# A change to a kernel

A Trainium2 kernel in raw Bass. Each change is traced through the code before it is run; then its result is given, and at the end why.

## The inputs

The reference program's inputs, by name, type and shape:

~~~text
L0_attn_x: float32 [4, 1024, 128]
L0_attn_w_q: float32 [128, 128]
L0_attn_w_k: float32 [128, 128]
L0_attn_w_v: float32 [128, 128]
L0_ffn_wg: float32 [128, 8]
L0_ffn_W: float32 [8, 128, 128]
L0_ffn_b: float32 [8, 128]
L1_attn_Wu: float32 [128, 128]
L1_attn_bu: float32 [128]
L1_attn_Wv: float32 [128, 128]
L1_attn_bv: float32 [128]
L1_attn_W1: float32 [64, 64]
L1_attn_b1: float32 [64]
L1_attn_W2: float32 [64, 64]
L1_attn_b2: float32 [64]
L1_attn_W3: float32 [64, 128]
L1_attn_b3: float32 [128]
L1_attn_Wo: float32 [128, 128]
L1_attn_bo: float32 [128]
L1_ffn_Wg: float32 [128, 8]
L1_ffn_W1: float32 [8, 128, 256]
L1_ffn_b1: float32 [8, 256]
L1_ffn_W2: float32 [8, 256, 128]
L1_ffn_b2: float32 [8, 128]
~~~

## The kernel

This version passes the check below. Parts that the changes do not touch are left out, as marked.

~~~python
from contextlib import ExitStack
import numpy as np
import concourse.bass as bass
from concourse import mybir
F32 = mybir.dt.float32
BF16 = mybir.dt.bfloat16
I32 = mybir.dt.int32
ALU = mybir.AluOpType
ACT = mybir.ActivationFunctionType
X = mybir.AxisListType.X
P = 128
D = 128
B, L = 4, 1024
T = B * L
# ... lines 15 to 23 left out
HT = NT // 2
# ... lines 25 to 29 left out
KS = (0, 4, 2, 10, 1, 9, 5, 13)
NC = len(KS)
# ... lines 32 to 35 left out
HALF = 2
W = (B // HALF) * D
# ... lines 38 to 40 left out
def _const_columns():
    at = 0
    for name, n in (("ident", P), ("before", P), ("mask", P), ("rank", E), ("e_cap", E),
                    ("carry", E * NT), ("carry_half", E * HT), ("decay", J), ("minus_half", J), ("tile_no", TILES1H),
                    ("token", NT), ("token2", NT), ("token2b", NT)):
        CONST[name] = (at, at + n)
        at += n
    return at
NCONST = _const_columns()
def dft_matrices():
    t = np.arange(P)
    fw = np.zeros((NC, 4, P, P))
    iv = np.zeros((NC, 4, P, P))
    for c, k1 in enumerate(KS):
# ... lines 55 to 58 left out
        fw[c] = co, -si, si, co
# ... lines 60 to 64 left out
    fw[0, 0, :, :64] = np.cos(th0)
    fw[0, 1, :, 64:] = np.cos(th8)
    fw[0, 2, :, :64] = np.sin(th0)
    fw[0, 2, :, 0] = (-1.0) ** t
    fw[0, 3, :, 64:] = np.sin(th8)
# ... lines 70 to 76 left out
    lay = lambda m: np.ascontiguousarray(m.transpose(2, 0, 1, 3).reshape(P, -1), np.float32)
    return lay(fw), lay(iv)
def rope_tables():
    theta = np.float32(10000.0 ** (-2.0 * (np.arange(D // 2) - 1.0) / D))
    ang = np.arange(L, dtype=np.float32)[:, None] * theta.astype(np.float32)[None, :]
    ang = ang.astype(np.float64)
    co = np.repeat(np.cos(ang), 2, axis=1).T
    si = np.repeat(np.sin(ang), 2, axis=1).T * np.where(np.arange(D) % 2, -1.0, 1.0)[:, None]
    return np.ascontiguousarray(np.stack([co, si], 1).reshape(P, -1), np.float32)
def position_table():
    pos = np.arange(L, dtype=np.float32)[:, None]
    div = np.exp(np.arange(0, FO, 2, dtype=np.float32) * np.float32(-(np.log(np.float32(10000.0)) / np.float32(FO))),
                 dtype=np.float64).astype(np.float32)
    ang = (pos * div.astype(np.float32)).astype(np.float32).astype(np.float64)
    pe = np.zeros((L, FO), np.float32)
    pe[:, 0::2] = np.sin(ang)
    pe[:, 1::2] = np.cos(ang)
    return np.ascontiguousarray(pe.T)
def constants():
    c = np.zeros((P, NCONST), np.float32)
    p = np.arange(P)
    put = lambda name, v: c.__setitem__((slice(None), slice(*CONST[name])), np.broadcast_to(v, (P, CONST[name][1] - CONST[name][0])))
    put("ident", np.eye(P))
    put("before", (p[:, None] < p[None, :]))
    put("mask", np.where(p[None, :] > p[:, None], -1e38, 0.0))
    e = np.arange(E)
    put("rank", E - e)
    put("e_cap", e * CAP)
    put("carry", np.tile(np.arange(NT) > 0, E))
    put("carry_half", np.tile(np.arange(HT) > 0, E))
    t = np.arange(L, dtype=np.float32).reshape(J, P).T
    put("decay", 0.5 * np.exp(np.float32(-0.01) * t))
    put("minus_half", -0.5)
    put("tile_no", np.arange(TILES1H))
    token = np.arange(T).reshape(NT, P).T
    c = c.view(np.int32)
    for name, v in (("token", token), ("token2", 2 * token), ("token2b", 2 * token + 1)):
        c[:, slice(*CONST[name])] = v
    return c.view(np.float32)
R0_REL, R0_OH, R0_CUM = 2, 6, 11
R1_AT, R1_STEPS = 15, 30
R1_REL, R1_M2, R1_OH, R1_CUM = 2, 7, 12, 18
def routing_step(h, step):
    return R1_AT + R1_STEPS * h + step
RAD_F = 22
N_L1W = E + 4
FILT_AT = (0, 2)
FILT_RADIX_AT, FILT_DFT_AT = 6, 9
SPLIT_AT = 12
TOKENS_AT = (23, 24, 29)
GATES_AT = (23, 24, 29)
NORM_AT = {22: [(0, 0), (0, 1)], 23: [(1, 0), (1, 1)], 28: [(2, 0), (2, 1)]}
COUNTS_AT = 25
PARTS = (slice(0, 96), slice(32, 64), slice(64, 96), slice(64, 96))
MOE0_FROM = 9
GROUP = CAP // P
ADD_BEFORE_MAX = {22: (8, 16), 27: (20, 24), 29: (24, 28), 31: (28, 30)}
ADD_BEHIND_ROW = {21: (0, 8), 26: (16, 20)}
ROUTING_BEFORE_MAX = {26: R1_STEPS}
ROUTING_BEHIND_ROW = {24: 12, 25: 10}
W_RING = 6
RING_PAIRS = W_RING // 2
W_COLS = H1 + 2 + 3 * D
B1_AT, W2_AT, B2_AT = H1, H1 + 2, H1 + 2 + 2 * D
PAIRS1 = TILES1 // 2
RING = (16, 15)
LAYER_TURNS = 16 * TILES0 // RING[0]
def turn(l, n):
    return 16 * (n // RING[l] + 1) + l * LAYER_TURNS
def projections_at(n):
    at = {1: [(0, 1)]}
    for b in range(1, B):
        at[J * b - 4] = [(b, 0)]
        at[J * b - 2] = [(b, 1)]
    return at.get(n, [])
def gates_at(n):
    return n in GATES_AT
def expert0_at(n):
    return [n - MOE0_FROM] if 0 <= n - MOE0_FROM < E else []
BV_AT, BU_AT, BO_AT = 0, D, 2 * D
# ... lines 157 to 181 stand in the diff
            return [("inv", NC * h + 2 * (r - at) + u) for u in range(2)]
        k = r - BACK_AT[h]
        if 0 <= k <= 4:
            return ([("yt", 4 * h + k)] if k < 4 else []) + ([("wo", 4 * h + k - 1)] if k else [])
    return []
def two_layer_kernel(nc, x_in, cst_in, rope_in, fw_in, iv_in, pe_in, wqk_in, wvg_in, w0_in, b0_in,
                     fsmall_in, wv_in, wu_in, wg1_in, bvuo_in, wo_in,
                      w12_in, out):
    ctx = ExitStack()
    with ctx:
        def sb(name, shape, dt=F32):
            return ctx.enter_context(nc.sbuf_tensor(name, shape, dt))
        def ps(name, shape):
            return ctx.enter_context(nc.psum_tensor(name, shape, F32))
        def sem(name):
            return ctx.enter_context(nc.semaphore(name))
        slots0 = nc.dram_tensor("slots0", (SLOTS0, ROWW), F32, kind="Internal").ap()
        slots1 = nc.dram_tensor("slots1", (SLOTS1, ROWW), F32, kind="Internal").ap()
        moe0 = nc.dram_tensor("moe0", (T, D), F32, kind="Internal").ap()
        moe1 = nc.dram_tensor("moe1", (2 * T, D), F32, kind="Internal").ap()
        xres = sb("xres", [P, NT, D])
        row = sb("row", [P, NT, ROWW])
        xT = sb("xT", [P, T])
        cst = sb("cst", [P, NCONST])
        identb = sb("identb", [P, P], BF16)
        beforeb = sb("beforeb", [P, P], BF16)
        maskb = sb("maskb", [P, P], BF16)
        onesb = sb("onesb", [P, P], BF16)
        w0 = sb("w0", [P, E, D])
        bias = sb("bias", [P, NBIAS])
        biasb = sb("biasb", [P, NBIAS], BF16)
        pickb = sb("pickb", [P, P], BF16)
        w12 = sb("w12", [P, E, W_COLS])
        ring = sb("ring", [P, W_RING * W_COLS])
        wv = sb("wv", [P, D])
        wu = sb("wu", [P, D])
        wg1 = sb("wg1", [P, E])
        wo = sb("wo", [P, D])
        mats = sb("mats", [P, NC, 4, P])
        hspec = sb("hspec", [P, NC, 2, D])
        hspec0 = sb("hspec0", [P, 2, 2, D])
        pair_w = [ring[:, 2 * n * W_COLS:2 * (n + 1) * W_COLS].rearrange("p (n h) -> p n h", h=W_COLS) for n in range(RING_PAIRS)]
        stats = sb("stats", [P, NT, 6])
        mv = sb("mv", [P, NT, 2])
        rstd = sb("rstd", [P, NT])
        veps = sb("veps", [P, NT])
        nbias = veps
        xs = sb("xs", [P, UNROLL, ROWW])
        ys = sb("ys", [P, UNROLL, D])
        xsT = sb("xsT", [P, 2, 2 * P])
        tables = sb("tables", [P, 6, E, NT])
        hT = sb("hT", [P, 4, P])
        late = sb("late", [P, GROUP * P])
        ecmp = late[0:1, 0:TILES1H * E].rearrange("p (n e) -> p n e", e=E)
        xsT0 = [hT[:, :, :].rearrange("p f q -> p (f q)"), late[:, :]]
        lg = sb("lg", [P, E, NT])
        ohb = sb("ohb", [P, E, NT], BF16)
        m1 = sb("m1", [P, NT])
        m2 = sb("m2", [P, NT])
        best = sb("best", [P, NT])
        gate0 = sb("gate0", [P, NT])
        gate1 = sb("gate1", [P, NT])
        gate2 = sb("gate2", [P, NT])
        em2 = sb("em2", [P, NT])
        slot0 = sb("slot0", [P, NT], I32)
        slot1 = sb("slot1", [P, NT], I32)
        slot2 = sb("slot2", [P, NT], I32)
        cnt_i = sb("cnt_i", [P, E], I32)
        cnt_t = sb("cnt_t", [P, E], I32)
        ntile = sb("ntile", [P, E])
        ctile = sb("ctile", [P, E])
        base = sb("base", [P, E])
        ones8 = sb("ones8", [P, E])
        ecnt = sb("ecnt", [1, TILES1H])
        expert = sb("expert", [1, TILES1], I32)
        WORK = 17408
        work = sb("work", [P, WORK])
        place = [0]
        def part(n, shape=None, **kw):
            a = work[:, place[0]:place[0] + n]
# ... lines 262 to 288 left out
        vv = [part(J * W, "p (j w) -> p j w", w=W) for _ in range(HALF)]
        spec0 = part(NC * 2 * W)
# ... lines 291 to 302 left out
        row_slots = [[xs[:, m, :] for m in range(UNROLL)] + [a[:, m, :] for m in range(RING[l] - UNROLL)]
                     for l, a in enumerate((ring_rows, w0_rows))]
        S = [ps(f"psS{n}", [P, 2, 512]) for n in range(2)]
# ... lines 306 to 330 left out
        x_loaded = [sem(f"x_loaded{g}") for g in range(B)]
# ... lines 332 to 339 left out
        mats_loaded = [sem(f"mats_loaded{c}") for c in range(NC)]
# ... lines 341 to 387 left out
        xs_loaded = [sem(f"xs_loaded{m}") for m in range(RING[0])]
        sent_back = [sem(f"sent_back{m}") for m in range(RING[0])]
# ... lines 390 to 396 left out
        y0_loaded = [sem(f"y0_loaded{g}") for g in range(B)]
# ... lines 398 to 406 left out
        rad = sem("rad")
# ... lines 408 to 411 left out
        b_full = sem("b_full")
        b_free = sem("b_free")
# ... lines 414 to 452 left out
        def pt_full_at(n, c):
            return sum(use[0] == "p" for use in T_USES[:T_AT[("p", n, c)] + 1])
        def wait_emptied(eng, uses, u):
# ... lines 456 to 462 left out
            else:
                if kind == "t":
                    n += 2 * B
# ... lines 466 to 472 left out
        def wait_c_emptied(eng, *use):
# ... lines 474 to 476 left out
            if kind == "rc":
                eng.wait_ge(rt, routing_step(n - 1, R1_CUM))
            else:
                done = {"vu": uv_taken, "t": tr_free, "g": lg1_done, "fw": x_free, "inv": b_free, "yt": yt_free, "wo": wo_done}
                eng.wait_ge(done[kind], n + 1 + (2 * B if kind == "t" else 0))
# ... lines 482 to 494 left out
        def wait_sent_back(eng, l, n):
            eng.wait_ge(sent_back[n % RING[l]], turn(l, n))
        def radix_forward(eng, steps, count, v, a, pm_, ej_, uv_):
# ... lines 498 to 502 left out
            def after(step):
                eng.wait_ge(steps, step)
            p_, m_ = pm_[:, 0], pm_[:, 1]
            if count[0]:
                after(count[0])
# ... lines 508 to 511 left out
            after(s1)
# ... lines 513 to 516 left out
            after(s2)
# ... lines 518 to 521 left out
            after(s4)
# ... lines 523 to 530 left out
            after(s8)
# ... lines 532 to 535 left out
            after(s12)
            did(stt(v[:, 0:2], m_[:, 2:4], -RC, v[:, 0:2], ALU.mult, ALU.add))
            yield
            s14 = did(stt(v[:, 4:6], p_[:, 2:4], -RC, v[:, 4:6], ALU.mult, ALU.add))
            yield
            after(s10)
            did(stt(uv_[:, 0, 0], ej_[:, 1, 1], -TAU, ej_[:, 0, 1], ALU.mult, ALU.add))
            yield
            s16 = did(stt(uv_[:, 0, 1], ej_[:, 0, 1], TAU, ej_[:, 1, 1], ALU.mult, ALU.add))
            yield
            after(s14)
            did(stt(uv_[:, 1, 0], v[:, 1], -TAU, v[:, 5], ALU.mult, ALU.subtract))
            yield
            s18 = did(stt(uv_[:, 1, 1], v[:, 5], -TAU, v[:, 1], ALU.mult, ALU.add))
            yield
            after(s16)
            did(stt(a[:, 4], uv_[:, 0], TC, ej_[:, :, 0], ALU.mult, ALU.add))
            yield
            did(stt(a[:, 5], uv_[:, 0], -TC, ej_[:, :, 0], ALU.mult, ALU.add))
            yield
            after(s18)
            did(stt(a[:, 6], uv_[:, 1], TC, v[:, 0:5:4], ALU.mult, ALU.add))
            yield
            did(stt(a[:, 7], uv_[:, 1], -TC, v[:, 0:5:4], ALU.mult, ALU.add))
            yield
        block = ctx.enter_context(nc.Block())
        @block.sync
        def _(sp):
            xv = x_in.rearrange("b (j p) d -> b p j d", p=P)
            for g in range(B):
                sp.dma_start(xres[:, J * g:J * (g + 1), :], xv[g]).then_inc(x_loaded[g], 16)
                if g == 0:
                    sp.dma_start(cst[:, :], cst_in).then_inc(cst_loaded, 16)
            sp.dma_start(wvg, wvg_in).then_inc(w_a_loaded, 16)
            sp.dma_start(wqk, wqk_in).then_inc(rope_loaded, 16)
            sp.dma_start(rope, rope_in).then_inc(rope_loaded, 16)
            sp.wait_ge(fill_ready, 2)
            def fill_slots(l, dst, n):
                for i in range(0, n, 8):
                    sp.dma_start(dst[i * P:(i + 8) * P, :].rearrange("(i p) w -> p i w", p=P),
                                 xs[:, :, :]).then_inc(slots_filled[l], 16)
            fill_slots(0, slots0, TILES0)
            sp.dma_start(w0[:, :, :], w0_in).then_inc(moe0_w_loaded, 16)
            sp.dma_start(y0.rearrange("p j d -> p (j d)"), b0_in.rearrange("e d -> (e d)").partition_broadcast(P)).then_inc(moe0_w_loaded, 16)
            sp.dma_start(bias[:, :], bvuo_in.partition_broadcast(P)).then_inc(bias_loaded, 16)
            for i in range(0, NT, 8):
                sp.dma_start(moe0[i * P:(i + 8) * P, :].rearrange("(i p) w -> p i w", p=P),
                             xs[:, :, 0:D]).then_inc(moe0_filled, 16)
            sp.dma_start(mats[:, :, :, :], fw_in).then_inc(fw_loaded, 16)
            fill_slots(1, slots1, TILES1)
            def load_rows(l, src, n):
                m = n % RING[l]
                if n >= RING[l]:
                    wait_sent_back(sp, l, n - RING[l])
                sp.dma_start(row_slots[l][m], src[n * P:(n + 1) * P, :]).then_inc(xs_loaded[m], 16)
            sp.wait_ge(slots_filled[0], 16 * TILES0 // 8)
            sp.wait_ge(moe0_filled, 16 * NT // 8)
            sp.wait_ge(slots_filled[1], 16 * TILES1 // 8)
            sp.wait_ge(sent0, 16 * NT)
            for n in range(TILES0):
                if n == UNROLL:
                    sp.wait_ge(rad_f, RAD_F)
                load_rows(0, slots0, n)
                if n == RING[0] - 1:
                    for a, b in [(w12[:, e, :], w12_in[e]) for e in range(E)] + [
                            (wv[:, :], wv_in), (wu[:, :], wu_in), (wg1[:, :], wg1_in), (wo[:, :], wo_in)]:
                        sp.dma_start(a, b).then_inc(l1_w_loaded, 16)
            for m in range(RING[0]):
                sp.wait_ge(sent_back[m], LAYER_TURNS)
            for g in range(B):
                if g == B - 1:
                    sp.wait_ge(y0_used, J)
                sp.dma_start(y0_groups[g], moe0[g * L:(g + 1) * L, :].rearrange("(j p) d -> p j d", p=P)).then_inc(y0_loaded[g], 16)
            def wait_sent1(h):
                for s, n in zip(sent1, (HT // 2, HT // 2, HT)):
                    sp.wait_ge(s, 16 * n * (h + 1))
            def load_mats(c, src):
                sp.dma_start(mats[:, c, :, :], src[:, c * 4 * P:(c + 1) * 4 * P]).then_inc(mats_loaded[c], 16)
            def inverse_mats(h, c):
                sp.wait_ge(x_full, NC * h + c + 1)
                load_mats(c, iv_in)
            wait_sent1(0)
            for n in range(TILES1):
# ... lines 619 to 632 stand in the diff
                        "(i p k) d -> p i k d", p=P, k=2)).then_inc(back_a_loaded[b], 16)
            ov = out.rearrange("b (j p) d -> p (b j) d", p=P)
            for b in range(2):
                sp.wait_ge(sums_a, 2 * J * (b + 1))
                sp.dma_start(ov[:, J * b:J * (b + 1), :], xres[:, J * b:J * (b + 1), :]).then_inc(stored, 16)
            sp.wait_ge(conv_done, 2 * HALF)
            for n in range(TILES1 - RING[1], TILES1):
                wait_sent_back(sp, 1, n)
            for m in range(NT // 8):
                q = NT // 8 + m
                sp.dma_start(moe_back[m], moe1[q * 1024:(q + 1) * 1024, :].rearrange(
                    "(i p k) d -> p i k d", p=P, k=2)).then_inc(back_loaded[m], 16)
            for m in range(NT // 8):
                q = NT // 8 + m
                sp.wait_ge(out_ready, m + 1)
                sp.dma_start(ov[:, 4 * q:4 * q + 4, :], xres[:, 4 * q:4 * q + 4, :]).then_inc(stored, 16)
            sp.wait_ge(stored, 16 * (2 + NT // 8))
        @block.gpsimd
        def _(pool):
            pool.memset(xs[:, :, 0:D], 0.0).then_inc(fill_ready, 1)
            pool.memset(xs[:, :, D:ROWW].bitcast(I32), 1 << 24).then_inc(fill_ready, 1)
            pool.memset(onesb[:, :], 1.0).then_inc(ones_done, 1)
            pool.memset(ones8[:, :], 1.0).then_inc(ones_done, 1)
            pool.wait_ge(cst_loaded, 16)
            ids = row[:, :, D:ROWW].rearrange("p i w -> p (i w)").bitcast(I32)
            pool.tensor_copy(ids, col("token").bitcast(I32)).then_inc(ids_done, 1)
            def inverse_std(k, a=0, n=J):
                g = slice(J * (k % B) + a, J * (k % B) + a + n)
                pool.wait_ge(aggr_done, J * k + a + n)
                pool.tensor_scalar(veps[:, g], mv[:, g, 1], 1e-5, None, ALU.add).then_inc(veps_done, n)
                pool.wait_ge(veps_done, J * k + a + n)
                pool.tensor_tensor(rstd[:, g], veps[:, g], col("minus_half")[:, 0:n], ALU.pow).then_inc(rstd_done, n)
            n_issued = [0]
            def after_issue(apart=ISSUES_APART):
                n_issued[0] += 1
                if n_issued[0] % apart == 0:
                    pool.wait_ge(issued, n_issued[0])
            def dispatch(h, k, i):
                i += HT * h
                pool.indirect_dma_start(slots1[:, :], bass.IndirectOffsetOnAxis(ap=(slot1, slot2)[k][:, i:i + 1], axis=0),
                                        row[:, i, :], None, bounds_check=SLOTS1 - 1, oob_is_err=False,
                                        engine_sem=issued).then_inc(sent1[2 if k else i % HT // 8], 16)
                after_issue(ISSUES_APART_IN_ROUNDS if h else ISSUES_APART)
            def second_ids(h, g):
                at = slice(HT * h + 8 * g, HT * h + 8 * g + 8)
                pool.wait_ge(sent1[g], 16 * HT // 2 * (h + 1))
                pool.tensor_copy(ids[:, at], col("token2b").bitcast(I32)[:, at]).then_inc(ids_done, 1)
            def scatter_rows(dst, slots, bound, done):
                for i in range(NT):
                    pool.indirect_dma_start(dst[:, :], bass.IndirectOffsetOnAxis(ap=slots[:, i:i + 1], axis=0),
                                            row[:, i, :], None, bounds_check=bound, oob_is_err=False,
                                            engine_sem=issued).then_inc(done, 16)
                    after_issue()
            def send_back(l, n, dst, bound):
                m = n % RING[l]
                pool.wait_ge(e_ys[l], n // 2 + 1 if l else n // GROUP + 1)
                pool.wait_ge(xs_loaded[m], turn(l, n))
                pool.indirect_dma_start(
                    dst[:, :], bass.IndirectOffsetOnAxis(ap=row_slots[l][m][:, D:ROWW].bitcast(I32), axis=0),
                    ys[:, n % UNROLL, :], None, bounds_check=bound, oob_is_err=False,
                    engine_sem=issued).then_inc(sent_back[m], 16)
                after_issue(ISSUES_APART_IN_ROUNDS if l else ISSUES_APART)
            for g in range(B):
                inverse_std(g)
            pool.wait_ge(xn_done, NT)
            pool.wait_ge(ids_done, 1)
            pool.wait_ge(slots_filled[0], 16 * TILES0 // 8)
            pool.wait_ge(slot0_ready, 1)
            scatter_rows(slots0, slot0, SLOTS0 - 1, sent0)
            pool.wait_ge(moe0_filled, 16 * NT // 8)
            for k in range(TILES0):
                send_back(0, k, moe0, T - 1)
            pool.wait_ge(sent0, 16 * NT)
            pool.tensor_copy(ids, col("token2").bitcast(I32)).then_inc(ids_done, 1)
            def second_norm(g):
                tiles = slice(J * g, J * g + J)
                inverse_std(B + g)
                pool.wait_ge(rstd_done, J * (B + g + 1))
                pool.tensor_tensor(nbias[:, tiles], mv[:, tiles, 0], rstd[:, tiles], ALU.mult).then_inc(neg_done, 1)
                pool.wait_ge(neg_done, g + 1)
# ... lines 713 to 719 left out
            def norms_in_scatter(j):
                if j == NORM_IN_SCATTER[0]:
                    second_norm(2)
                if j in NORM_IN_SCATTER[1:]:
                    inverse_std(2 * B - 1, J // 2 * (NORM_IN_SCATTER.index(j) - 1), J // 2)
# ... lines 725 to 743 left out
            for j in range(SCATTER_IN_PRELUDE):
                dispatch_second(j)
            for p in range(PAIRS1):
                for n in (2 * p, 2 * p + 1):
                    send_back(1, n, moe1, 2 * T - 1)
                for j in range(SCATTER_PIECES):
                    at = SCATTER_IN_PRELUDE + SCATTER_PIECES * p + j
                    if at < 2 * HT:
                        dispatch_second(at)
        @block.scalar
        def _(act):
# ... lines 755 to 783 left out
            for g in range(B):
# ... lines 785 to 830 left out
            def take_transposed(u, bank):
                act.wait_ge(tr_full, 2 * B + u + 1)
# ... lines 833 to 889 left out
            def take_projection(u):
# ... lines 891 to 895 left out
                b, j = divmod(4 * q, J)
                o = vv[b // 2][:, j:j + 4, (b % 2) * D:(b % 2 + 1) * D] if unit < 8 else uu[:, 4 * q:4 * q + 4, :]
                act.activation(o, c_bank("vu", u).rearrange("p (t d) -> p t d", d=D), ACT.Copy).then_inc(uv_taken, 1)
            def take_inverse(v):
                act.wait_ge(b_full, v + 1)
                act.activation(spec[v // NC][:, v % NC, :, :].rearrange("p a w -> p (a w)"),
# ... lines 902 to 918 left out
            act.wait_ge(y0_used, (B - 1) * J)
            for r in range(PRELUDE, PAIRS1):
                if 0 <= r + 2 < PAIRS1:
                    copy_weights(r + 2)
                for kind, k in conv_at(r):
                    if kind == "vu":
# ... lines 925 to 930 left out
                    if kind == "rc":
# ... lines 932 to 948 left out
        def _(pe):
            def mm(o, lhsT, rhs, start=True, stop=True):
                return pe.matmul(o, lhsT, rhs, start=start, stop=stop)
            def transpose_tokens(k):
                for u in range(2):
# ... lines 954 to 956 left out
                    for q in range(4):
                        i = 4 * (n % 8) + q
                        pe.wait_ge(xn_done, NT * (k // B) + i + 1)
# ... lines 960 to 997 left out
            def filter_spectrum(u):
                pe.wait_ge(fw_loaded, 16)
                pe.wait_ge(rad_f, RAD_F)
# ... lines 1001 to 1053 left out
            def gates(g, bank):
                pe.wait_ge(l1_w_loaded, 16 * N_L1W)
                for i in range(J * g, J * g + J):
                    pe.wait_ge(tr_free, 2 * B + i // 4 + 1)
                    last = mm(bank[:, (i % J) * E:(i % J) * E + E], xT[:, i * P:(i + 1) * P], wg1[:, :])
                last.then_inc(g_full, 1)
            def expert0_rows(e):
                wait_emptied(pe, T_USES, T_AT[("x", e)])
                for t in range(GROUP):
                    k = GROUP * e + t
                    pe.wait_ge(xs_loaded[k % RING[0]], turn(0, k))
                    last = pe.transpose(t_bank("x", e)[:, t * P:(t + 1) * P], row_slots[0][k % RING[0]][:, 0:D], ident)
# ... lines 1066 to 1075 left out
            for g in range(B):
# ... lines 1077 to 1121 left out
            def project_vu(u):
                wait_c_emptied(pe, "vu", u)
                unit = VU_ORDER[u]
                o = c_bank("vu", u)
# ... lines 1126 to 1134 left out
            def forward(u):
                if u % NC == 0:
                    pe.wait_ge(rad, RAD_F * (u // NC + 1))
                pe.wait_ge(*((mats_loaded[u % NC], 32) if u >= NC else (fw_loaded, 16)))
                wait_c_emptied(pe, "fw", u)
                o = c_bank("fw", u)
                dft([o[:, 0:W], o[:, W:2 * W]], spec[u // NC][:, u % NC, :, :], u % NC, x_full)
            def inverse(v):
                hf, c = divmod(v, NC)
# ... lines 1144 to 1147 left out
                dft([o[:, 0:W], o[:, W:2 * W]], spec[hf][:, c, :, :], c, b_full)
            def transpose_y(q):
# ... lines 1150 to 1152 left out
                for t in range(4):
                    b, j = divmod(4 * q + t, J)
# ... lines 1155 to 1166 left out
            def expert_rows(p):
                if p:
                    pe.wait_ge(e_xT[1], p)
                for t in range(2):
                    n = 2 * p + t
                    pe.wait_ge(xs_loaded[n % RING[1]], turn(1, n))
                    last = pe.transpose(TP[0][:, t * P:(t + 1) * P], row_slots[1][n % RING[1]][:, 0:D], ident)
# ... lines 1174 to 1196 left out
            for r in range(PRELUDE, PAIRS1):
                if 0 <= r:
                    expert_out(r)
                for kind, k in conv_at(r):
                    if kind == "vu":
# ... lines 1202 to 1208 left out
                    if kind == "rc":
                        wait_c_emptied(pe, "rc", k)
                        routing_counts(k, c_bank("rc", k))
                    if kind == "fw":
# ... lines 1213 to 1224 left out
        def _(dve):
            tt, stt, ts = dve.tensor_tensor, dve.scalar_tensor_tensor, dve.tensor_scalar
            def norm_stats(k):
                g = k % B
                if k < B:
# ... lines 1230 to 1235 left out
            def norm_rows(k, a=0, n=J):
                g = k % B
# ... lines 1238 to 1284 left out
            def routing1(h, bank):
                rel, score, oh1, oh2 = table(REL, h), table(SCORE, h), table(OH1, h), table(OH2, h)
                at = slice(HT * h, HT * h + HT)
# ... lines 1288 to 1300 left out
                yield from inverse_sum(h, HT, gate1[:, at])
                yield from rstep(tt(gate2[:, at], em2[:, 0:HT], gate1[:, at], ALU.mult))
# ... lines 1303 to 1312 left out
                for o, onehot, m in ((slot1, oh1, m1), (slot2, oh2, m2)):
                    yield from rstep(tt(flat(rel), flat(score), flat(onehot), ALU.mult))
                    yield from rstep(dve.tensor_reduce(m[:, 0:HT], ei(rel), X, ALU.add))
                    dve.tensor_copy(o[:, at], m[:, 0:HT]).then_inc(slot1_ready, 1)
# ... lines 1317 to 1320 left out
            def take(steps, count):
                for _ in range(count):
                    next(steps, None)
# ... lines 1324 to 1326 left out
            n_rad = [0]
            def did(ins):
                ins.then_inc(rad, 1)
                n_rad[0] += 1
                return n_rad[0]
            def after(step):
                dve.wait_ge(rad, step)
            def radix_inverse(a, v):
# ... lines 1335 to 1340 left out
                after(s2)
# ... lines 1342 to 1345 left out
                after(s4)
# ... lines 1347 to 1354 left out
                after(s6)
# ... lines 1356 to 1367 left out
                after(s14)
# ... lines 1369 to 1378 left out
                after(s19)
# ... lines 1380 to 1387 left out
                after(s21)
                s24 = did(ts(m_[:, 1:4:2], m_[:, 1:4:2], RC, None, ALU.mult))
                yield
                after(s24)
# ... lines 1392 to 1399 left out
                after(s26)
                did(tt(v01_45, v01_45, ej[:, :, :], ALU.add))
                after(n_rad[0])
# ... lines 1403 to 1461 left out
            def add_experts(i):
                g, j = divmod(i, J)
                dve.wait_ge(y0_loaded[g], 16)
                dve.wait_ge(o_done, i + 1)
                stt(xres[:, i, :], y0_groups[g][:, j, :], gate0[:, i:i + 1], xres[:, i, :], ALU.mult, ALU.add).then_inc(y0_used, 1)
            def tile_stats(i):
                dve.wait_ge(y0_used, i + 1)
                dve.bn_stats(stats[:, i, :], xres[:, i, :]).then_inc(stats_done, 1)
            def tile_aggr(i):
                dve.wait_ge(stats_done, NT + i + 1)
                dve.bn_aggr(mv[:, i, :], stats[:, i, :]).then_inc(aggr_done, 1)
            def add_tiles(first, end):
                for stage in (add_experts, tile_stats, tile_aggr):
                    for i in range(first, end):
                        stage(i)
            dve.wait_ge(rope_loaded, 32)
            rotate(0, 0)
            dve.wait_ge(vg_free, 16)
            dve.wait_ge(cst_loaded, 16)
            first_layer_routing = routing0()
            take(first_layer_routing, R0_OH)
            row_max(0)
            finish(first_layer_routing)
            filter_radix = radix_forward(dve, rad_f, [0], filt_v, filt_spec, filt_pm, filt_ej, filt_uv)
            first_routing = routing1(0, o_bank("c", 1))
            for n in range(NT):
                for b, h in projections_at(n):
                    rotate(b, h)
                if n - 1 in FILT_AT:
                    filter_cubic(FILT_AT.index(n - 1))
                if n - 2 in FILT_AT:
                    filter_gelu(FILT_AT.index(n - 2))
                if n == FILT_RADIX_AT:
                    dve.wait_ge(filt_v_done, J)
                if n in ADD_BEFORE_MAX:
                    add_tiles(*ADD_BEFORE_MAX[n])
                take(first_routing, ROUTING_BEFORE_MAX.get(n, 0))
                if n + 1 < NT:
                    row_max(n + 1)
                dve.wait_ge(exp_done, n + 1)
                dve.reciprocal(rrec[:, n:n + 1], rsum[:, n:n + 1]).then_inc(rrec_done, 1)
                take_pt(n)
                if n:
                    attention_row(n - 1)
                if FILT_RADIX_AT <= n < FILT_DFT_AT:
                    for _ in range(RAD_F // (FILT_DFT_AT - FILT_RADIX_AT) + 1):
                        next(filter_radix, None)
                if 0 <= n - SPLIT_AT < 2 * len(PARTS) - 1 and (n - SPLIT_AT) % 2:
                    k = (n - SPLIT_AT + 1) // 2
                    dve.wait_ge(split_done, k)
                    tt(bias[PARTS[k], :], bias[PARTS[k], :], biasb[PARTS[k], :], ALU.subtract).then_inc(split_sub, 1)
                for e in expert0_at(n - 1):
                    dve.wait_ge(moe0_w_loaded, 32)
                    expert0_bias(e)
                if n in ADD_BEHIND_ROW:
                    add_tiles(*ADD_BEHIND_ROW[n])
                take(first_routing, ROUTING_BEHIND_ROW.get(n, 0))
                if n == NT - 1:
                    norm_rows(2 * B - 1, 0, J // 2)
                    add_tiles(NT - 2, NT - 1)
            attention_row(NT - 1)
            add_tiles(NT - 1, NT)
            norm_rows(2 * B - 1, J // 2, J // 2)
            def product(u):
                hf, c = divmod(u, NC)
                dve.wait_ge(x_full, u + 1)
                if u:
                    dve.wait_ge(y_ready, u)
                t_ = prod
                for a in range(2):
                    shape, x_ = ([P, 2, 2, D], "p (a b d) -> p a b d") if c == 0 else ([P, 4, D], "p (a d) -> p a d")
                    kw = dict(a=2, d=D) if c == 0 else dict(d=D)
                    h_ = hspec0[:, a, :, :].unsqueeze(2) if c == 0 else hspec[:, c, a, :].unsqueeze(1)
                    o_ = t_[a].rearrange("p a w -> p (a w)").rearrange(x_, **kw)
                    tt(o_, c_bank("fw", u).rearrange(x_, **kw), h_.to_broadcast(shape), ALU.mult).then_inc((pmul, x_free)[a], 1)
                dve.wait_ge(pmul, u + 1)
                dve.wait_ge(x_free, u + 1)
                y = spec[hf][:, c]
                tt(y[:, 0], t_[0][:, 0], t_[1][:, 1], ALU.subtract)
                tt(y[:, 1], t_[0][:, 1], t_[1][:, 0], ALU.add).then_inc(y_ready, 1)
# ... lines 1542 to 1547 stand in the diff
                    tt(v_, v_, uu[:, J * b:J * b + J, :], ALU.mult).then_inc(conv_done, 1)
                    yield
            def first_sums():
                for b in range(2):
                    dve.wait_ge(back_a_loaded[b], 16)
                    dve.wait_ge(wo_done, 4)
                    for k, gate in enumerate((gate1, gate2)):
                        if k:
                            dve.wait_ge(sums_a, 2 * J * b + J)
                        for j in range(J):
                            i = J * b + j
                            stt(xres[:, i, :], moe_back_a[b][:, j, k, :], gate[:, i:i + 1], xres[:, i, :], ALU.mult,
                                ALU.add).then_inc(sums_a, 1)
                            yield
            def radix_passes():
                dve.wait_ge(uv_taken, 4)
                yield from radix_forward(dve, rad, n_rad, vv[0], spec[0], pm, ej, uv)
                dve.wait_ge(uv_taken, 16)
                yield from radix_forward(dve, rad, n_rad, vv[1], spec[1], pm, ej, uv)
                for hf in range(HALF):
                    yield from radix_back(hf)
            def add_y(q):
                dve.wait_ge(wo_full, q + 1)
                r_ = xres[:, 4 * q:4 * q + 4, :]
                tt(r_, c_bank("wo", q).rearrange("p (t d) -> p t d", d=D), r_, ALU.add).then_inc(wo_done, 1)
            def expert1_out(p):
                m = 2 * p % UNROLL
                for n in (2 * p, 2 * p + 1):
                    if n >= UNROLL:
                        wait_sent_back(dve, 1, n - UNROLL)
                dve.wait_ge(e_y[1], p + 1)
                tt(ys[:, m:m + 2, :], O[p % 2][:, 0:2 * D].rearrange("p (t d) -> p t d", d=D),
# ... lines 1580 to 1592 stand in the diff
                expert1_out(r)
                for kind, k in conv_at(r):
                    if kind == "fw":
                        product(k)
                    if kind == "wo":
                        add_y(k)
                take(passes, pieces - pieces // 2)
                if r >= SUM_AT:
                    take(sums, SUM_PIECES)
            assert next(passes, None) is None
            finish(sums)
            for m in range(NT // 8):
                dve.wait_ge(back_loaded[m], 16)
                q = NT // 8 + m
                r_ = xres[:, 4 * q:4 * q + 4, :]
                for t in range(4):
                    i = 4 * q + t
                    last = stt(xres[:, i, :], moe_back[m][:, t, 0, :], gate1[:, i:i + 1], xres[:, i, :], ALU.mult, ALU.add)
                last.then_inc(out_a, 1)
                dve.wait_ge(out_a, m + 1)
                dve.wait_ge(gated2, m + 1)
                tt(r_, r_, moe_back[m][:, :, 1, :], ALU.add).then_inc(out_ready, 1)
def kernel(**inputs):
    import concourse.bacc as bacc
    from concourse.bass_utils import run_bass_kernel_spmd
    a = {k: np.asarray(v) for k, v in inputs.items()}
    fw, iv = dft_matrices()
    wq, wk = a["L0_attn_w_q"], a["L0_attn_w_k"]
    swap = np.arange(D) ^ 1
    args = {
        "x": a["L0_attn_x"],
        "cst": constants(),
        "rope": rope_tables(),
        "fw": fw,
        "iv": iv,
        "pe": position_table(),
        "wqk": np.concatenate([wq.T, wq[swap].T, wk.T, wk[swap].T], 1),
        "wvg": np.concatenate([a["L0_attn_w_v"].T, a["L0_ffn_wg"]], 1),
        "w0": a["L0_ffn_W"].transpose(2, 0, 1),
        "b0": a["L0_ffn_b"],
        "fsmall": np.concatenate([
            np.pad(np.concatenate([a["L1_attn_W1"], a["L1_attn_W2"]], 1), ((0, 1), (0, 0))),
            np.concatenate([a["L1_attn_W3"], a["L1_attn_b3"][None]], 0),
            np.pad(np.stack([a["L1_attn_b1"], a["L1_attn_b2"]], 1), ((0, 1), (0, 0)))], 1),
        "wv": a["L1_attn_Wv"],
        "wu": a["L1_attn_Wu"],
        "wg1": a["L1_ffn_Wg"],
        "bvuo": np.concatenate([a["L1_attn_bv"], a["L1_attn_bu"], a["L1_attn_bo"]]),
        "wo": a["L1_attn_Wo"],
        "w12": np.concatenate([
            a["L1_ffn_W1"],
            a["L1_ffn_b1"].reshape(E, 2, P).transpose(0, 2, 1),
            a["L1_ffn_W2"].reshape(E, 2, P, D).transpose(0, 2, 1, 3).reshape(E, P, 2 * D),
            np.broadcast_to(a["L1_ffn_b2"][:, None, :], (E, P, D))], 2),
    }
    nc = bacc.Bacc("TRN2", target_bir_lowering=False, num_devices=1, dynamic_dma_scratch_size=4096)
    arrays, aps = {}, []
    for name, v in args.items():
        v = np.ascontiguousarray(v)
        arrays[f"in_{name}"] = v
        aps.append(nc.dram_tensor(f"in_{name}", v.shape, mybir.dt.from_np(v.dtype), kind="ExternalInput").ap())
    aps.append(nc.dram_tensor("out", (B, L, D), F32, kind="ExternalOutput").ap())
    two_layer_kernel(nc, *aps)
    return run_bass_kernel_spmd(nc, [arrays], core_ids=[0]).results[0]["out"]
~~~

## The check

Each version is built for the chip and then run in the instruction-level simulator with its race detector on. The run must end, and the outputs must be finite and agree with the reference within bounds. A version can fail by a data race, a semaphore race, a deadlock, NaN or inf, wrong values, a read of memory that it has not written, or a refusal by the build. The simulator fills memory that was never written with NaN and refuses most reads of bytes that still belong to an earlier tile.

## Change 1, to the kernel above

~~~diff
--- before.py
+++ after.py
@@ -157,25 +157,24 @@
 NBIAS = 3 * D
 PRELUDE = -3
 VU_ORDER = (0, 1, 2, 3, 8, 9, 10, 11, 4, 5, 12, 13, 6, 7, 14, 15)
-FORWARD_AT, INVERSE_AT, BACK_AT = (None, 4), (0, 8), (14, 21)
-RADIX_FIRST = 10
-RADIX_AT = {0: 6, 1: 6, 2: 5, 3: 5, 4: 1, 5: 1, 6: 1, 7: 1}
-RADIX_AT.update({r: 5 if r in (8, 9, 10, 14, 15, 16) else 4 for r in range(8, 21)})
+FORWARD_AT, INVERSE_AT, BACK_AT = (0, 8), (4, 12), (18, 26)
+RADIX_IN_ROUTING = (10, 4)
+RADIX_AT = {**{r: 2 for r in range(4)}, 4: 4, 5: 4, 6: 3, 7: 3, **{r: 2 for r in range(8, 12)}, **{r: 4 for r in range(12, 25)}, 17: 3, 25: 3}
 SUM_AT, SUM_PIECES = 26, 4
-SCATTER_IN_PRELUDE, SCATTER_PIECES = 20, 2
-NORM_IN_SCATTER = (6, 14, 24)
-FIRST_INV_MATS = {3: (0, 1), 5: (2, 3), 14: (4, 5, 6, 7)}
-INV_MATS_AFTER, FW_MATS_AFTER = 24, 16
+SCATTER_IN_PRELUDE, SCATTER_PIECES = 6, 2
+NORM_IN_SCATTER = (6, 10, 18)
+MATS_FROM = RING[1]
 BACK_A_AFTER = 58
 ISSUES_APART = 2
 ISSUES_APART_IN_ROUNDS = 2
 def conv_at(r):
     if r == PRELUDE:
         vu = [("vu", k) for k in range(len(VU_ORDER))]
-        return (vu[:5] + [("t", 2 * B - 2), ("t", 2 * B - 1)] + vu[5:8] + [("g", B - 1)] + vu[8:12] + [("rc", 2)] + vu[12:]
-                + [("fw", c) for c in range(NC)])
-    if FORWARD_AT[1] <= r < FORWARD_AT[1] + NC // 2:
-        return [("fw", NC + 2 * (r - FORWARD_AT[1]) + u) for u in range(2)]
+        return (vu[:4] + [("t", 2 * B - 2), ("t", 2 * B - 1)] + vu[4:7] + [("g", B - 1)] + vu[7:11] + [("rc", 2)] + vu[11:])
+    for h in range(HALF):
+        at = FORWARD_AT[h]
+        if at <= r < at + NC // 2:
+            return [("fw", NC * h + 2 * (r - at) + u) for u in range(2)]
     for h in range(HALF):
         at = INVERSE_AT[h]
         if at <= r < at + NC // 2:
@@ -619,14 +618,12 @@
                 if n == TILES1H:
                     wait_sent1(1)
                 load_rows(1, slots1, n)
-                if n in FIRST_INV_MATS:
-                    for c in FIRST_INV_MATS[n]:
-                        inverse_mats(0, c)
-                if 0 <= n - INV_MATS_AFTER < NC:
-                    inverse_mats(1, n - INV_MATS_AFTER)
-                if 0 <= n - FW_MATS_AFTER < NC:
-                    sp.wait_ge(b_full, n - FW_MATS_AFTER + 1)
-                    load_mats(n - FW_MATS_AFTER, fw_in)
+                k, c = divmod(n - MATS_FROM, NC)
+                if k in (0, 2):
+                    inverse_mats(k // 2, c)
+                if k == 1:
+                    sp.wait_ge(b_full, c + 1)
+                    load_mats(c, fw_in)
                 b = n - BACK_A_AFTER
                 if 0 <= b < 2:
                     sp.dma_start(moe_back_a[b], moe1[2 * L * b:2 * L * (b + 1), :].rearrange(
@@ -1542,6 +1539,7 @@
             def radix_back(hf):
                 dve.wait_ge(y_ready, NC * (hf + 1))
                 dve.wait_ge(b_free, NC * (hf + 1))
+                after(n_rad[0])
                 yield from radix_inverse(spec[hf], vv[hf])
                 for b in range(2 * hf, 2 * hf + 2):
                     v_ = vv[hf][:, :, (b % 2) * D:(b % 2 + 1) * D]
@@ -1580,13 +1578,12 @@
                    pair_w[p % RING_PAIRS][:, :, B2_AT:W_COLS], ALU.add).then_inc(e_ys[1], 1)
             passes, sums = radix_passes(), first_sums()
             second_routing = routing1(1, c_bank("rc", 2))
-            take(passes, RADIX_FIRST)
+            take(passes, RADIX_IN_ROUTING[0])
             take(second_routing, R1_OH)
-            take(passes, RAD_F - RADIX_FIRST)
+            take(passes, RADIX_IN_ROUTING[1])
             finish(second_routing)
+            take(passes, RAD_F - sum(RADIX_IN_ROUTING))
             dve.wait_ge(hspec_done, 4)
-            for c in range(NC):
-                product(c)
             for r in range(PAIRS1):
                 pieces = RADIX_AT.get(r, 0)
                 take(passes, pieces // 2)
~~~

### Trace

1. The diff, hunk by hunk.
- Hunk 1: both halves' "fw" move into rounds 0-3 and 8-11, "inv" to 4-7 and 12-15, yt/wo to 18-22 and 26-30. `RADIX_AT`, `RADIX_IN_ROUTING`, the scatter constants and the prelude order change; `MATS_FROM` = 15. Touches `rad`, `x_full`, `b_full`, `b_free`, `y_ready`, `uv_taken`, the C banks.
- Hunk 2: SP loads `mats` by `divmod(n - MATS_FROM, NC)`; touches `mats_loaded`, `x_full`, `b_full`, `xs_loaded`, `sent_back`.
- Hunk 3: `after(n_rad[0])` added in `radix_back`; semaphore `rad`.
- Hunk 4: DVE splits the first 22 radix steps 10/4/8; the prelude `product(c)` loop goes.

2. Sizes. J = 8, NT = 32, NC = 8, RAD_F = 22, RING[1] = 15, UNROLL = 8 (from `fill_slots`). TILES1 is left out; `BACK_A_AFTER + 1` = 59 and `wo` in round 30 need PAIRS1 ≥ 31.

3. Radix budget. `RADIX_AT`: rounds 0-3 give 8, rounds 4-7 give 14, total 22 = RAD_F. So `rad` reaches 44 at the end of DVE round 7, as `forward(8)` needs in PE round 8. Rounds 8-11 give 8, rounds 12-16 give 20, round 17 gives 3: 31. Rounds 18-24 give 28, round 25 gives 3: 31. In the old table rounds 0-7 gave 26 and rounds 8-20 gave 58, total 84; the new total is 22 + 31 + 31 = 84. The totals agree. `radix_back(0)` must finish by round 17 for `yt` in 18, and `radix_back(1)` by 25 for `yt` in 26, with about 31 pieces each. The body of `radix_inverse` is partly left out, so its yield count cannot be formed; the budget fits 84 − 22 = 62 = 2 × 31.

4. When does `radix_back(0)` start? The 22nd `next` of the second forward pass stops at its last yield, in round 7. The next `next` is `take(passes, pieces // 2)` at the start of round 8 (1 piece). It waits `y_ready ≥ 8` (`product(7)` in DVE round 3, already issued) and `b_free ≥ 8` (ACT `take_inverse(7)`, round 7, after PE `inverse(7)` in round 7). PE round 7 needs DVE work only up to round 7. No cycle here.

5. When does `radix_back(1)` start? With 31 pieces per half, at round 18 or in the last piece of 17. It needs `y_ready ≥ 16` (round 11) and `b_free ≥ 16` (round 15). Both lie earlier in the streams, so the wait is met.

6. `after(n_rad[0])`. In the old order and the new, `radix_back(0)` follows the second forward pass on the shared `pm`, `ej`, `uv`. The added wait is on DVE's own increments, all issued before it, so the value is reached; it only adds ordering.

7. SP loads. n < 15 gives negative k, no load. n = 15..22: k = 0, `inverse_mats(0, c)` waits `x_full ≥ c + 1`. n = 23..30: k = 1, waits `b_full ≥ c + 1`, loads `fw_in`. n = 31..38: k = 2, waits `x_full ≥ 9 + c`. Each `mats_loaded[c]` gets 16, 32, 48 in the same order as before (inverse 0, forward, inverse 1); `forward` waits 32 for u ≥ 8, which matches. Each overwrite of `mats[:, c]` follows the semaphore of the matmul that read it. The waits in `inverse` are left out.

8. Can SP and PE block each other? `load_rows(1, n)` for n ≥ 15 waits `sent_back` of n − 15, which needs `e_ys[1] ≥ (n−15)//2 + 1`, DVE round (n−15)//2, after `expert_out` of that PE round.
- n = 15: needs round 0 out; then `x_full ≥ 1` (PE round 0). n = 22: row 7, round 3; `x_full ≥ 8`, PE round 3. PE in round 3 needs rows up to 2(3 + 3) + 1 = 13 if `expert_rows` runs PRELUDE ahead (the line is left out); those were issued before n = 15.
- PE round 4 needs inverse mats 0, 1 (n = 15, 16): available after rounds 0. Round 7 needs c = 6, 7 (n = 21, 22), needing round 3. Rows for round 7 reach at most 21, issued by then.
- n = 23: row 8, round 4; `b_full ≥ 1`, PE round 4. n = 30: round 7, `b_full ≥ 8`, round 7. PE round 8 needs c = 0, 1 (n = 23, 24) and rows to at most 23; round 11 needs n = 29, 30 and rows to at most 29.
- n = 31: round 8, `x_full ≥ 9`, round 8. n = 38: round 11, `x_full ≥ 16`, round 11. PE round 12 needs n = 31, 32; round 15 needs 37, 38.
Every SP wait at n lies in round (n−15)//2, while PE round r needs n ≤ 2r + 8, whose wait lies in round ≤ r − 4. The gap holds throughout.

9. `wait_sent1(1)` at n = TILES1H, whose value is left out. Pool dispatches the second half: 6 in the prelude, then at = 6 + 2p + j, reaching 31 at p = 12. Pool round p needs `send_back` of rows 2p, 2p + 1 ≤ 25. If TILES1H were under 26, SP would block before loading row 25; with TILES1 ≥ 62 a half is at least 31. PE needs row 31 or later no earlier than round 12 or 13, and Pool round 12 needs only `expert_out(12)`, the first work of PE round 12. With a half of 31, mats loads at n ≥ 31 would wait too; PE round 12's `inverse(8)` needs n = 31, after `expert_out(12)`, so Pool can finish and release SP. DVE `expert1_out(12)` comes before anything that depends on that inverse. The chain is tight and closes.

10. Prelude order. `NORM_IN_SCATTER` = (6, 10, 18) against `SCATTER_IN_PRELUDE` = 6: if indexed by `at`, the norms at 6, 10, 18 would fall in rounds 0, 2, 6, which need `e_ys[1]`. But `norm_rows(2B − 1, …)` on DVE precedes all rounds and needs those `rstd`. The old value 24 also exceeded the old prelude 20, so `norms_in_scatter` belongs to the first-half scatter, in lines left out. There j = 18 needs `aggr_done` for tile 31, which DVE gives without needing later dispatches as far as printed.

11. DVE prelude. `uv_taken ≥ 4` needs vu[:4], now first on PE. Routing steps need "g" and "rc", which PE issues after the "t" transposes (xn rows done on DVE before). The second pass waits `uv_taken ≥ 16` in round 0; the vu list needs only ACT and `rt` for "rc", given by `finish(second_routing)`. PE `forward(0)` in round 0 needs `rad ≥ 22`, given before DVE's loop. `product(k)` now runs through `conv_at(r)` after `hspec_done`; the removed loop's waits live inside `product`.

12. Aliasing. `spec[1]` is now written from round 0 to 7 as before; `first_sums` waits `wo_done ≥ 4` (round 22) at round 26, and `moe_back_a` placement is left out: its load at n = 58 follows round 21, while `radix_back(1)` now runs to round 25. If it aliases `vv[0]`, the last reads are `yt` 3 in PE round 21; `expert_out(21)` precedes that read, so an overlap with `vv[0]` would be unordered. The deciding lines are not printed.

13. Weighing. The printed counts agree and every traced wait closes. The riskiest access is the reload of `mats[:, c]`, closed by `sp.wait_ge(x_full, NC * h + c + 1)` and `sp.wait_ge(b_full, c + 1)`; the unseen `moe_back_a` placement remains a possible race. The version is expected to pass.

Verdict before the run: it passes the check (chance of passing: 62 in 100).

### Result

The version passed the check. It also gave the right result on a Trainium2 chip.

## Why change 1 passed

A near version failed with a data race:

~~~text
RaceCondition: Single-core race (core 0)
WRITE(work) without proper synchronization with prior op READ(work) which is DVE instruction #597, but this WRITE is only synchronized with DVE instructions through #595.
Prior Instruction I-7148 : DVE TensorScalarPtr out=[dt.float32@xT_set+2560:[[4096, 128], [1, 512]]] in=[dt.float32@work_set+16384:[[17408, 128], [1, 512]], -0.9238795325112867, dt.float32@work_set+15360:[[17408, 128], [512, 2], [1, 256]]] op0=AluOpType.mult reverse0=False op1=AluOpType.add reverse1=False apply_transpose=False is_tensor_scalar_addr=False is_scalar_tensor_tensor=True is_tensor_tensor_scan=False negate_second_output=False  update:S[rad]++1
[cut]
~~~

From that version to this one:

~~~diff
--- before.py
+++ after.py
@@ -1540,4 +1540,5 @@
                 dve.wait_ge(y_ready, NC * (hf + 1))
                 dve.wait_ge(b_free, NC * (hf + 1))
+                after(n_rad[0])
                 yield from radix_inverse(spec[hf], vv[hf])
                 for b in range(2 * hf, 2 * hf + 2):
~~~

The tight place is the handover from the second `radix_forward` to `radix_back(0)`. Rounds 0 to 7 now take 8 + 14 = 22 steps, so `radix_inverse` starts in the first `take(passes, pieces // 2)` of round 8, ahead of `product(8)`.

In the kernel before the change, that pass ended in round 3. Round 4 ran `product(8)` first, whose `x_full` wait stood behind `pe.wait_ge(rad, RAD_F * (u // NC + 1))`, that is `rad` ≥ 44. The new schedule removes that cover, and the waits `y_ready` ≥ 8 and `b_free` ≥ 8 concern only half 0.

The message's prior instruction matches `stt(a[:, 5], uv_[:, 0], -TC, ej_[:, :, 0], ...)`: output offset 2560 = 5 × 512, second input `[512, 2], [1, 256]`. It is DVE #597. The write was synchronized through #595, likely `s18`, the last step that the pass waits for. The write itself is cut; it is likely an early step of `radix_inverse` into `ej` or `uv`.

`after(n_rad[0])` waits for `rad` ≥ 44 and covers those reads. The deciding rule comes from the message and the added line together: the race detector can refuse a write after a read of the same bytes, even on one engine, unless a wait or an explicit drain orders them. The Trainium skill (VectorE: DVE Perf Modes) measures same-engine read-after-write only; no chip run of the near version is shown.

The trace in hindsight. The outcome was reached without weighing the real risk. Step 6 held the deciding line and named the shared `pm`, `ej`, `uv`, but checked only that the wait is met, and step 13 named the `mats` reload as riskiest. Step 4 placed `radix_back(0)` at the start of round 8 without seeing that `product(8)` no longer precedes it.

Step 12 is false in "written from round 0 to 7 as before": the old table finished that pass in round 3 (6 + 6 + 5 + 5 = 22).

Steps 2, 3, 7, 8, 9, 10 and 12 rested on left-out lines. The run settles those doubts: no deadlock at `wait_sent1(1)` and no race on the `moe_back_a` load.

To carry over. When a schedule change moves interleaved passes that share scratch on one engine, find which wait ordered the last reads of one pass before the first writes of the next in the old order, and check that it still stands between them.
